# Finer-grained hand-over between the vector, tensor, scalar, DMA and gpsimd engines in the four-layer GNN kernel: per-group normalise and split, earlier source-row transposes, two-part table store

A Trainium2 kernel in raw Bass, reviewed for correctness before it was run.

## The reference

~~~python
import numpy as np
import jax
import jax.numpy as jnp
def _softmax(x, axis=-1):
    return jax.nn.softmax(x, axis=axis)
def _gelu(x):
    return jax.nn.gelu(x, approximate=True)
def _silu(x):
    return jax.nn.silu(x)
def _sigmoid(x):
    return jax.nn.sigmoid(x)
def _layernorm(x, axis=-1, eps=1e-05):
    m = jnp.mean(x, axis=axis, keepdims=True)
    v = jnp.var(x, axis=axis, keepdims=True)
    return (x - m) / jnp.sqrt(v + eps)
def _scatter_add(tgt, idx, src, axis=0):
    return tgt.at[idx].add(src)
def _segment_sum(src, seg, n):
    return jax.ops.segment_sum(src, seg, n)
kernel_name = 'mk_gnn_resnorm_d4_gnn_r8_37c6e9'
def setup_inputs(seed: int=0):
    np.random.seed(seed)
    _w = jnp.asarray
    def _rec_inputs():
        import jax
        import jax.numpy as jnp
        _gk = jax.random.key(seed)
        x = -0.0005121 + 1.001 * jax.random.normal(jax.random.fold_in(_gk, 1), (6250, 64), jnp.float32)
        src = jax.random.randint(jax.random.fold_in(_gk, 2), (200000,), 0, 6250, jnp.int32)
        dst = jnp.minimum((6250 * jax.random.uniform(jax.random.fold_in(_gk, 3), (200000,)) ** 2.0).astype(jnp.int32), 49999)
        _o = jnp.argsort(dst, stable=True)
        src = src[_o]
        dst = dst[_o]
        return (x, src, dst)
    x, src, dst = _rec_inputs()
    def _L0_gnn_setup():
        import jax, jax.numpy as jnp
        import numpy as np
        NUM_NODES = 6250
        NUM_EDGES = 100000
        IN_CH = 64
        OUT_CH = 64
        key = jax.random.key(seed)
        k1, k2, k3, k4 = jax.random.split(key, 4)
        x = jax.random.normal(k1, (NUM_NODES, IN_CH), dtype=jnp.float32)
        edge_index = jax.random.randint(k2, (2, NUM_EDGES), 0, NUM_NODES, dtype=jnp.int32)
        W = jax.random.normal(k3, (IN_CH, OUT_CH), dtype=jnp.float32) * 0.05
        b = jax.random.normal(k4, (OUT_CH,), dtype=jnp.float32) * 0.05
        return {'x': x, 'edge_index': edge_index, 'W': W, 'b': b}
    _L0_gnn_all = _L0_gnn_setup()
    _L0_gnn_in = {k: v for k, v in _L0_gnn_all.items() if k in ('W', 'b')}
    del _L0_gnn_all
    def _L1_gnn_setup():
        import jax, jax.numpy as jnp
        import numpy as np
        N_NODES = 6250
        N_EDGES = 125000
        D_IN = 64
        D_OUT = 64
        key = jax.random.key(seed)
        kx, ks, kd, ku, kv = jax.random.split(key, 5)
        x = jax.random.normal(kx, (N_NODES, D_IN), dtype=jnp.float32)
        src = jax.random.randint(ks, (N_EDGES,), 0, N_NODES)
        dst = jax.random.randint(kd, (N_EDGES,), 0, N_NODES)
        std = float(np.sqrt(2.0 / (D_IN + D_OUT)))
        U = jax.random.normal(ku, (D_OUT, D_IN), dtype=jnp.float32) * std
        V = jax.random.normal(kv, (D_OUT, D_IN), dtype=jnp.float32) * std
        return {'x': x, 'src': src, 'dst': dst, 'U': U, 'V': V}
    _L1_gnn_all = _L1_gnn_setup()
    _L1_gnn_in = {k: v for k, v in _L1_gnn_all.items() if k in ('U', 'V')}
    del _L1_gnn_all
    def _L2_gnn_setup():
        import jax, jax.numpy as jnp
        import numpy as np
        N_NODES = 12500
        N_EDGES = 200000
        F_IN = 64
        F_OUT = 64
        key = jax.random.key(seed)
        k1, k2, k3, k4 = jax.random.split(key, 4)
        x = jax.random.normal(k1, (N_NODES, F_IN), dtype=jnp.float32)
        edge_index = jax.random.randint(k2, (2, N_EDGES), 0, N_NODES, dtype=jnp.int64)
        lim = 1.0 / np.sqrt(2 * F_IN)
        W = jax.random.uniform(k3, (F_OUT, 2 * F_IN), minval=-lim, maxval=lim, dtype=jnp.float32)
        b = jax.random.uniform(k4, (F_OUT,), minval=-lim, maxval=lim, dtype=jnp.float32)
        return {'x': x, 'edge_index': edge_index, 'num_nodes': N_NODES, 'W': W, 'b': b}
    _L2_gnn_all = _L2_gnn_setup()
    _L2_gnn_in = {k: v for k, v in _L2_gnn_all.items() if k in ('W', 'b')}
    del _L2_gnn_all
    def _L3_gnn_setup():
        import jax, jax.numpy as jnp
        import numpy as np
        N, E, D = (6250, 100000, 64)
        key = jax.random.key(seed)
        ks = jax.random.split(key, 8)
        s = 1.0 / np.sqrt(2 * D)
        inp = {'node_emb': jax.random.normal(ks[0], (N, D), dtype=jnp.float32), 'edge_index': jax.random.randint(ks[1], (2, E), 0, N, dtype=jnp.int64), 'W1': jax.random.normal(ks[2], (2 * D, D), dtype=jnp.float32) * s, 'b1': jnp.zeros((D,), dtype=jnp.float32), 'W2': jax.random.normal(ks[3], (D, D), dtype=jnp.float32) * (1.0 / np.sqrt(D)), 'b2': jnp.zeros((D,), dtype=jnp.float32), 'Wg': jax.random.normal(ks[4], (D, D), dtype=jnp.float32) * (1.0 / np.sqrt(D)), 'bg': jnp.zeros((D,), dtype=jnp.float32)}
        return inp
    _L3_gnn_all = _L3_gnn_setup()
    _L3_gnn_in = {k: v for k, v in _L3_gnn_all.items() if k in ('W1', 'b1', 'W2', 'b2', 'Wg', 'bg')}
    del _L3_gnn_all
    return {'x': x, 'src': src, 'dst': dst, 'L0_gnn_W': _L0_gnn_in['W'], 'L0_gnn_b': _L0_gnn_in['b'], 'L1_gnn_U': _L1_gnn_in['U'], 'L1_gnn_V': _L1_gnn_in['V'], 'L2_gnn_W': _L2_gnn_in['W'], 'L2_gnn_b': _L2_gnn_in['b'], 'L3_gnn_W1': _L3_gnn_in['W1'], 'L3_gnn_b1': _L3_gnn_in['b1'], 'L3_gnn_W2': _L3_gnn_in['W2'], 'L3_gnn_b2': _L3_gnn_in['b2'], 'L3_gnn_Wg': _L3_gnn_in['Wg'], 'L3_gnn_bg': _L3_gnn_in['bg']}
def reference(x, src, dst, L0_gnn_W, L0_gnn_b, L1_gnn_U, L1_gnn_V, L2_gnn_W, L2_gnn_b, L3_gnn_W1, L3_gnn_b1, L3_gnn_W2, L3_gnn_b2, L3_gnn_Wg, L3_gnn_bg):
    import jax
    import jax.numpy as jnp
    def _L0_gnn_ref(x, edge_index, W, b):
        import jax, jax.numpy as jnp
        import numpy as np
        NUM_NODES = 6250
        NUM_EDGES = 100000
        IN_CH = 64
        OUT_CH = 64
        row, col = (edge_index[0], edge_index[1])
        deg = jax.ops.segment_sum(jnp.ones_like(col, dtype=jnp.float32), col, num_segments=NUM_NODES)
        deg_inv_sqrt = jnp.where(deg > 0, (deg + 1e-16) ** (-0.5), 0.0)
        norm = deg_inv_sqrt[row] * deg_inv_sqrt[col]
        msg = norm[:, None] * x[row]
        agg = jax.ops.segment_sum(msg, col, num_segments=NUM_NODES)
        return jax.nn.relu(agg @ W + b)
    def _L1_gnn_ref(x, src, dst, U, V):
        import jax, jax.numpy as jnp
        import numpy as np
        N_NODES = 6250
        N_EDGES = 125000
        D_IN = 64
        D_OUT = 64
        agg = jax.ops.segment_sum(x[src], dst, num_segments=x.shape[0])
        out = jax.nn.relu(jnp.einsum('nd,od->no', x, U) + jnp.einsum('nd,od->no', agg, V))
        return out
    def _L2_gnn_ref(x, edge_index, num_nodes, W, b):
        import jax, jax.numpy as jnp
        import numpy as np
        N_NODES = 12500
        N_EDGES = 200000
        F_IN = 64
        F_OUT = 64
        src = edge_index[0]
        dst = edge_index[1]
        agg = jax.ops.segment_sum(x[src], dst, num_segments=num_nodes)
        deg = jax.ops.segment_sum(jnp.ones((edge_index.shape[1],), dtype=x.dtype), dst, num_segments=num_nodes)
        agg = agg / jnp.maximum(deg, 1.0)[:, None]
        h = jnp.concatenate([agg, x], axis=-1)
        out = h @ W.T + b
        return out
    def _L3_gnn_ref(node_emb, edge_index, W1, b1, W2, b2, Wg, bg):
        import jax, jax.numpy as jnp
        import numpy as np
        src, dst = (edge_index[0], edge_index[1])
        pair_emb = jnp.concatenate([node_emb[src], node_emb[dst]], axis=-1)
        h = jax.nn.relu(pair_emb @ W1 + b1)
        interaction = h @ W2 + b2
        gate = jax.nn.sigmoid(interaction @ Wg + bg)
        gated = interaction * gate
        N = node_emb.shape[0]
        summed = jax.ops.segment_sum(gated, src, num_segments=N)
        counts = jax.ops.segment_sum(jnp.ones((src.shape[0],), dtype=gated.dtype), src, num_segments=N)
        pooled = summed / jnp.maximum(counts, 1.0)[:, None]
        return pooled
    edge_index = jnp.stack([src, dst])
    x = _layernorm(x + _L0_gnn_ref(x, edge_index, L0_gnn_W, L0_gnn_b), axis=-1)
    x = _layernorm(x + _L1_gnn_ref(x, src, dst, L1_gnn_U, L1_gnn_V), axis=-1)
    x = _layernorm(x + _L2_gnn_ref(x, edge_index, 6250, L2_gnn_W, L2_gnn_b), axis=-1)
    x = _layernorm(x + _L3_gnn_ref(x, edge_index, L3_gnn_W1, L3_gnn_b1, L3_gnn_W2, L3_gnn_b2, L3_gnn_Wg, L3_gnn_bg), axis=-1)
    return x
_drawn_inputs = setup_inputs
def setup_inputs(seed=0):
    import zlib
    import numpy as np
    out = dict(_drawn_inputs(seed))
    spreads = {'L3_gnn_b1': (0.0, 0.1), 'L3_gnn_b2': (0.0, 0.1), 'L3_gnn_bg': (0.0, 0.744)}
    factors = {}
    for name, (base, spread) in spreads.items():
        noise = np.random.default_rng([zlib.crc32(name.encode()), seed]).standard_normal(out[name].shape)
        drawn = base * np.exp(spread * noise) if base else spread * noise
        out[name] = jnp.asarray(drawn.astype(out[name].dtype))
    for name, factor in factors.items():
        out[name] = (out[name] * factor).astype(out[name].dtype)
    return out
~~~

## The kernel before

This version passed the check below.

Parts that the change does not touch are left out, as marked.

~~~python
from contextlib import ExitStack
import numpy as np
import concourse.bass as bass
from concourse import mybir
from concourse.alu_op_type import AluOpType as ALU
ACT = mybir.ActivationFunctionType
F32 = mybir.dt.float32
BF16 = mybir.dt.bfloat16
I32 = mybir.dt.int32
AX_X = mybir.AxisListType.X
P = 128
NODES = 6250
EDGES = 200000
D = 64
EPS = 1e-5
NT = -(-NODES // P)
NTP = NT + NT % 2
EG = -(-NTP // 8)
FULL = NODES // P
REST = NODES - FULL * P
ID_BITS = 13
LOG = 18
COLS = (1 << LOG) // P
COL_BITS = LOG - 7
ONE_BITS = 0x40000000
KEY_MASK = (1 << (2 * ID_BITS)) - 1
SENTINEL = float(np.uint32(ONE_BITS | KEY_MASK).view(np.float32))
EP = 125
EC = EDGES // EP
assert EP * EC == EDGES and EDGES < 1 << LOG and NODES < 1 << ID_BITS
LEVELS = 3
MCOLS = NT * P
CUT = [0, -(-NT // 2), NT]
MTILES = LEVELS * NT + 1
SKIP = 1 << 30
SC = 16
CHUNKS = -(-EDGES // (P * 2 * SC)) * 2 * SC
ROUNDS = CHUNKS // SC
HB = 8
G = 4
GROUPS = -(-EDGES // (P * G))
ITEMS = GROUPS + NT - 1
ITEMS += (-ITEMS) % 4
IC = ITEMS * G
ICB = -(-IC // P)
RING = 8
GLAG = 2
GR = -(-GROUPS // RING) * RING
SORT_X, SORT_Y = "x", "y"
def sort_plan():
    steps, cur = [], 0
    def add(kind, **how):
        nonlocal cur
        steps.append(dict(how, kind=kind, src=cur, dst=1 - cur))
        cur = 1 - cur
    def col(bit):
        return bit - COL_BITS if bit >= COL_BITS else bit
    for k in range(1, COL_BITS):
        for j in range(k - 1, -1, -1):
# ... lines 60 to 63 left out
    for k in range(COL_BITS + 1, LOG + 1):
        add("turn", bit=None)
        for j in range(k - 1, 6, -1):
            add("stage", stride=col(j), direction=col(k) if k < LOG else None, unflip=(j == k - 1))
        add("turn", bit=k if k < LOG else None)
        for j in range(6, -1, -1):
            add("stage", stride=j, direction=None, unflip=False)
    return steps
def build_gnn(nc, x_in, src_in, dst_in, w0, b0, u1, v1, w2l, b2l, w1, b1, w2, b2, wg, bg, out):
    plan = sort_plan()
    turns = [n for n, s in enumerate(plan) if s["kind"] == "turn"]
    last = len(plan)
    adj = nc.dram_tensor("adjacency", [MTILES * P, MCOLS], BF16).ap()
    adj_cells = adj.rearrange("a (b o) -> (a b) o", o=1)
    b_table = nc.dram_tensor("b_table", [NTP * P, D], F32).ap()
    src_rows = nc.dram_tensor("src_rows", [ICB * P, P], BF16).ap()
    with ExitStack() as ctx:
        def sb(name, shape, dt):
            return ctx.enter_context(nc.sbuf_tensor(name, shape, dt))
        def sem(name):
            return ctx.enter_context(nc.semaphore(name))
# ... lines 85 to 119 left out
        X = sb("X", [P, NTP, D], F32)
        AGG = sb("AGG", [P, NTP, D], F32)
# ... lines 122 to 152 left out
        BGT = ring(RING, G * D, F32).rearrange("p s (j f) -> p s j f", j=G)
        BT = ring(4, G * D, F32)
        AT = ring(4, 3 * D, BF16)
        SROW = ring(4, G * P, BF16)
        OT = ring(2, G * P, BF16)
        OS = ring(4, G * P, F32).rearrange("p s (j n) -> p s j n", j=G)
        SG = ring(2, G * D, F32).rearrange("p s (j f) -> p s j f", j=G)
        MG = ring(2, G * D, F32).rearrange("p s (j f) -> p s j f", j=G)
        H = ring(2, G * P, F32)
        srct = sb("srct", [P, 2, P], BF16)
        gidx = sb("gidx", [P, RING, G], I32)
        ps = ctx.enter_context(nc.psum_tensor("ps", [P, 8, 512], F32))
# ... lines 165 to 193 left out
        gidx_ready = sem("gidx_ready")
        src_turned = sem("src_turned")
        src_turned_copied = sem("src_turned_copied")
        sorted_step = sem("sorted_step")
        turned = sem("turned")
        turn_out = sem("turn_out")
        zeroed = sem("zeroed")
        cells_kept = sem("cells_kept")
        stored = [sem("stored0"), sem("stored1")]
        hot_ready = sem("hot_ready")
        hot_used = sem("hot_used")
        items_ready = sem("items_ready")
        item_copied = sem("item_copied")
        rows_landed = [sem(f"rows_landed{n}") for n in range(4)]
        rows_free = sem("rows_free")
        split_ready = sem("split_ready")
        agg_ready = sem("agg_ready")
        table_out = sem("table_out")
        srows_out = [sem("srows_out0"), sem("srows_out1")]
        srow_landed = [sem(f"srow_landed{n}") for n in range(4)]
        b_landed = [sem(f"b_landed{n}") for n in range(RING)]
        groups_landed = sem("groups_landed")
        rounds_landed = sem("rounds_landed")
        group_uses = sem("group_uses")
        at_ready = sem("at_ready")
# ... lines 219 to 230 left out
        class Seq:
            def __init__(self, eng, s):
                self.eng, self.s, self.n = eng, s, 0
            def done(self, ins):
                self.n += 1
                ins.then_inc(self.s, 1)
                return self.n
            def link(self, ins):
                self.done(ins)
# ... lines 240 to 243 left out
        def scan_ap(col, n):
            return col.to_broadcast([col.shape[0], n])
        def over_f(v):
            return v.unsqueeze(2).to_broadcast([P, v.shape[1], D])
        @block.vector
        def _(e):
# ... lines 250 to 309 left out
            S = keys[last % 2]
# ... lines 311 to 348 left out
            K = tmp_i
            q.link(e.tensor_scalar(K, sorted_y.bitcast(I32)[:, 0:CHUNKS], KEY_MASK, None, ALU.bitwise_and))
            I = keys[0].bitcast(I32)[:, 0:CHUNKS]
            J = keys[1].bitcast(I32)[:, 0:CHUNKS]
# ... lines 353 to 411 left out
            q.link(e.tensor_tensor_scan(srow[0:1, 2, 0:NT], scan_ap(ones[0:1, :], NT), srow[0:1, 1, 0:NT],
                                        0.0, ALU.mult, ALU.add))
            tile_ends = tile_tab[0:1, 0:NT]
            q.link(e.tensor_copy(tile_ends, srow[0:1, 2, 0:NT]))
# ... lines 416 to 419 left out
            q.link(e.tensor_scalar(need_tab[0:1, 0:whole], pair_ends, (P * SC).bit_length() - 1, None,
                                   ALU.logical_shift_right))
            q.link(e.tensor_scalar(srow[0:1, 5, 0:1], srow[0:1, 0, 1:2], float(LEVELS * ROUNDS - 1), None, ALU.mult))
            q.link(e.tensor_scalar(need_tab[:], need_tab[:], srow[0:1, 5, 0:1], 1.0, ALU.max, ALU.add))
            q.link(e.tensor_scalar(tile_ends, tile_ends, 9, None, ALU.logical_shift_right))
# ... lines 425 to 428 left out
            q.done(e.tensor_scalar(item_cmp[:], item_i[:], small[0:NT, 8:9], None, ALU.is_gt))
            q.link(e.tensor_tensor(small[0:NT, 9:10], small[0:NT, 8:9], part_f[0:NT, :], ALU.subtract))
            q.mark("item_cmp", e.tensor_scalar(group_cmp[:], item_i[0:NT - 1, 0:GR], small[0:NT - 1, 9:10], None,
                                               ALU.is_ge))
            e.wait_ge(item_tiles, 1)
            q.link(e.tensor_copy(tile_tab[0:1, 0:ITEMS], ps[0:1, 6, 0:ITEMS]))
            q.link(e.tensor_tensor(chunk_tab[:], item_i[0:1, :], tile_tab[0:1, 0:ITEMS], ALU.subtract))
            q.done(e.tensor_scalar(group_tab[0:1, 0:ITEMS], chunk_tab[:], 1.0, None, ALU.add))
            q.link(e.tensor_scalar(slot_tab[0:1, 0:ITEMS], chunk_tab[:], RING - 1, None, ALU.bitwise_and))
            q.done(e.tensor_scalar(chunk_tab[:], chunk_tab[:], float(G), None, ALU.mult))
            e.wait_ge(group_uses, 1)
            q.done(e.scalar_tensor_tensor(out=last_use[:], in0=ps[0:1, 5, 0:GR], scalar=1.0,
                                          in1=item_i[0:1, 0:GR], op0=ALU.add, op1=ALU.add))
            mark["items"] = q.n
            e.wait_ge(deg_root, 1)
            q.link(e.tensor_scalar(scale[:, 3, 0:NT], deg[:, 0, :], 0.0, None, ALU.is_gt))
            q.link(e.reciprocal(stat[:, 1, 0:NT], stat[:, 0, 0:NT]))
            q.link(e.tensor_tensor(scale[:, 0, 0:NT], stat[:, 1, 0:NT], scale[:, 3, 0:NT], ALU.mult))
            def split(v, rest):
                q.link(e.tensor_copy(x3[:, 0:NTP, 0:D], v))
                q.link(e.tensor_tensor(rest, v, x3[:, 0:NTP, 0:D], ALU.subtract))
                q.link(e.tensor_copy(x3[:, 0:NTP, D:2 * D], rest))
                q.link(e.tensor_tensor(rest, rest, x3[:, 0:NTP, D:2 * D], ALU.subtract))
                q.link(e.tensor_copy(x3[:, 0:NTP, 2 * D:], rest))
            def layernorm():
                q.link(e.tensor_reduce(stat[:, 0, :], X[:], AX_X, ALU.add))
                q.link(e.tensor_scalar(stat[:, 0, :], stat[:, 0, :], -1.0 / D, None, ALU.mult))
                q.link(e.tensor_tensor(X[:], X[:], over_f(stat[:, 0, :]), ALU.add))
                q.link(e.tensor_tensor(T1[:], X[:], X[:], ALU.mult))
                q.link(e.tensor_reduce(stat[:, 1, :], T1[:], AX_X, ALU.add))
                return q.done(e.tensor_scalar(stat[:, 1, :], stat[:, 1, :], 1.0 / D, EPS, ALU.mult, ALU.add))
            def normalise(n):
                e.wait_ge(root_ready, n)
                q.link(e.reciprocal(stat[:, 0, :], stat[:, 2, :]))
                q.link(e.tensor_tensor(X[:], X[:], over_f(stat[:, 0, :]), ALU.mult))
            e.wait_ge(x_landed, 32)
            e.wait_ge(fill_done, 1)
            for layer in range(3):
                if layer == 0:
                    q.link(e.tensor_tensor(T1[:], X[:], over_f(scale[:, 0, :]), ALU.mult))
                    split(T1[:], AGG[:])
                else:
                    split(X[:], AGG[:])
                for lev in range(1, LEVELS):
                    q.done(e.tensor_scalar(x3[:, lev * NT:(lev + 1) * NT, :], x3[:, 0:NT, :],
                                           float(256 ** lev), None, ALU.mult))
                q.done(e.memset(x3[:, LEVELS * NT, :], 0.0))
                if layer == 1:
                    e.wait_ge(src_turned_copied, ICB)
                q.done(e.memset(psf[:, 0:7 * 512], 0.0))
                mark[f"split{layer}"] = q.n
                e.wait_ge(agg_ready, layer + 1)
                if layer == 1:
                    q.done(e.tensor_copy(AGG[:, 0:NT, :], acc_ps))
                else:
                    sc = scale[:, 0 if layer == 0 else 1, 0:NT]
                    q.done(e.tensor_tensor(AGG[:, 0:NT, :], acc_ps, over_f(sc), ALU.mult))
                q.done(e.memset(AGG[:, NT:NTP, :], 0.0))
                mark[f"agg{layer}"] = q.n
                e.wait_ge(dve, q.n)
                for g in range(EG):
                    t0, t1 = 8 * g, min(8 * g + 8, NTP)
                    w = (t1 - t0) * D
                    n = layer * EG + g
                    if layer:
                        e.wait_ge(x_turned, n - EG + 1)
                        q.mark(f"xT{layer}_{g}", e.tensor_copy(xT[:, 0:w], ps[:, 2 + g % 2, 0:w]))
                    e.wait_ge(product, n + 1)
                    o = ps[:, 4 + g % 2, 0:w].rearrange("p (t f) -> p t f", f=D)
                    xs = X[:, t0:t1, :]
                    if layer == 1:
                        q.done(e.scalar_tensor_tensor(out=xs, in0=o, scalar=0.0, in1=xs, op0=ALU.max, op1=ALU.add))
                    else:
                        bb = bias[:, layer // 2, :].unsqueeze(1).to_broadcast([P, t1 - t0, D])
                        q.link(e.tensor_tensor(T1[:, t0:t1, :], o, bb, ALU.add))
                        if layer == 0:
                            q.done(e.scalar_tensor_tensor(out=xs, in0=T1[:, t0:t1, :], scalar=0.0, in1=xs,
                                                          op0=ALU.max, op1=ALU.add))
                        else:
                            q.done(e.tensor_tensor(xs, T1[:, t0:t1, :], xs, ALU.add))
                    mark[f"out{layer}_{g}"] = q.n
                e.wait_ge(dve, q.n)
                mark[f"var{layer}"] = layernorm()
                normalise(layer + 1)
                mark[f"x{layer}"] = q.n
            for g in range(EG):
                t0, t1 = 8 * g, min(8 * g + 8, NTP)
                w = (t1 - t0) * D
                e.wait_ge(pair_turned, g + 1)
                q.mark(f"pT_{g}", e.tensor_copy(xT[:, 0:w], ps[:, g % 2, 0:w]))
                e.wait_ge(pair_product, g + 1)
                q.done(e.tensor_copy(T1[:, t0:t1, :], ps[:, 2 + g % 2, 0:w].rearrange("p (t f) -> p t f", f=D)))
                q.mark(f"p_{g}", e.tensor_copy(AGG[:, t0:t1, :],
                                               ps[:, 4 + g % 2, 0:w].rearrange("p (t f) -> p t f", f=D)))
            e.wait_ge(dve, q.n)
            mark["b_rows"] = q.n
            e.wait_ge(table_out, 16)
            split(T1[:], AGG[:])
            q.done(e.memset(AGG[:], 0.0))
            q.done(e.memset(H[D:D + 1, :, :], 1.0))
            e.wait_ge(dve, q.n)
            mark["a_split"] = q.n
            def make_hot_t(i, rnd, s, first):
                e.wait_ge(srow_landed[s], 16 * rnd + 16)
                if not first:
                    e.wait_ge(h_ps_ready, i - 1)
                e.tensor_scalar(OT[:, s % 2, :], SROW[:, s, :], part_f[:, 0:1], None,
                                ALU.is_equal).then_inc(ot_ready, 1)
            def make_hot(i, s, first):
                if not first:
                    e.wait_ge(sum_ready, i - 3)
                for j in range(G):
                    ins = e.tensor_scalar(OS[:, s, j, :], iota_f[:], src_items[:, bass.ds(G * i + j, 1)],
                                          None, ALU.is_equal)
                ins.then_inc(os_ready, 1)
            def gated(i, u, first):
# ... lines 545 to 547 left out
                e.tensor_tensor(MG[:, u, :, :], SG[:, u, :, :],
                                ps[:, 2 + u, :].rearrange("p (j f) -> p j f", j=G)[:, :, 0:D],
                                ALU.mult).then_inc(gated_ready, 1)
            def add_sum(i, u):
                tile_reg = e.snap(e.value_load(tile_tab[0:1, bass.ds(i, 1)], min_val=0, max_val=NTP - 1))
                e.wait_ge(sum_ready, i + 1)
                e.wait_ge(sum_taken, i + 1)
                a = AGG[:, bass.ds(tile_reg, 1), :].rearrange("p a f -> p (a f)")
                e.tensor_tensor(a, a, ps[:, 4 + u, 0:D], ALU.add).then_inc(sum_taken, 1)
            e.sem_inc(sum_taken, 1)
            for i in range(4):
                make_hot_t(i, 0, i, i < 2)
# ... lines 560 to 563 left out
                make_hot(i, i, True)
            with e.Fori(1, ITEMS // 4) as r:
                for s in range(4):
                    i = 4 * r + s
# ... lines 568 to 570 left out
                    make_hot(i, s, False)
            for i in (ITEMS - 2, ITEMS - 1):
                gated(i, i % 2, False)
            for i in range(ITEMS - 3, ITEMS):
                add_sum(i, i % 2)
            e.wait_ge(sum_taken, ITEMS + 1)
            q.link(e.tensor_tensor(AGG[:], AGG[:], over_f(scale[:, 2, :]), ALU.mult))
            q.link(e.tensor_tensor(X[:], X[:], AGG[:], ALU.add))
            mark["var3"] = layernorm()
            normalise(4)
            mark["final"] = q.n
        @block.gpsimd
        def _(e):
            def const(ins):
                ins.then_inc(consts, 1)
            const(e.memset(ident[:], 0.0))
            const(e.memset(ones[:], 1.0))
            const(e.memset(T1[:], 0.0))
            const(e.memset(X[:], 0.0))
            const(e.memset(wb[:], 0.0))
# ... lines 591 to 596 left out
            const(e.iota(part_i[:], pattern=[[0, 8]], base=0, channel_multiplier=1))
            const(e.iota(item_i[:], pattern=[[1, ITEMS]], base=0, channel_multiplier=0))
            e.wait_ge(consts, 13)
            const(e.affine_select(out=ident[:], in_=ident[:], compare_op=ALU.not_equal, fill=1.0, base=0,
                                  pattern=[[-1, P]], channel_multiplier=1))
            e.wait_ge(dve, mark["ctl"])
            n_pairs = e.snap(e.value_load(ctl[0:1, 2:3], min_val=ROUNDS // 2, max_val=LEVELS * ROUNDS // 2))
            e.wait_ge(fill_done, 1)
            cells = cell[:].rearrange("p a b -> p (a b)")
            digits = digit[:].rearrange("p a b -> p (a b)")
            def store_round(pair, h, first):
                c0 = (2 * pair + h) * SC
                if not first:
                    e.wait_ge(stored[h], 16 * SC * pair)
                    e.sem_inc(rounds_landed, 1)
                e.tensor_copy(cell_r[:, h, :], cells[:, bass.ds(c0, SC)]).then_inc(cells_kept, 1)
                e.tensor_copy(digit_r[:, h, :], digits[:, bass.ds(c0, SC)]).then_inc(cells_kept, 1)
                e.wait_ge(cells_kept, 4 * pair + 2 * h + 2)
                e.sem_inc(passed, 1)
                for c in range(SC):
                    e.indirect_dma_start(
                        out=adj_cells, out_offset=bass.IndirectOffsetOnAxis(ap=cell_r[:, h, c:c + 1], axis=0),
                        in_=digit_r[:, h, c:c + 1], in_offset=None,
                        bounds_check=MTILES * P * MCOLS - 1, oob_is_err=False).then_inc(stored[h], 16)
            for h in range(2):
                store_round(0, h, True)
            with e.Fori(1, n_pairs) as pair:
                for h in range(2):
                    store_round(pair, h, False)
            for h in range(2):
                e.wait_ge(stored[h], 16 * SC * n_pairs)
                e.sem_inc(rounds_landed, 1)
            e.wait_ge(table_out, 16)
            e.wait_ge(dve, mark["a_split"])
            def gather_group(rnd, s, first):
                g = RING * rnd + s
                if not first or s >= GLAG:
                    e.wait_ge(b_landed[(s - GLAG) % RING], 16 * G * (rnd + (s >= GLAG)))
                    e.sem_inc(groups_landed, 1)
                e.tensor_copy(gidx[:, s, :], dst_i[:, bass.ds(G * g, G)]).then_inc(gidx_ready, 1)
                if not first:
                    used = e.snap(e.value_load(last_use[0:1, bass.ds(g - RING, 1)], min_val=1, max_val=ITEMS))
                    e.wait_ge(b_copied, used)
                e.wait_ge(gidx_ready, g + 1)
                e.sem_inc(passed, 1)
                for j in range(G):
                    e.indirect_dma_start(
                        out=BGT[:, s, j, :], out_offset=None, in_=b_table,
                        in_offset=bass.IndirectOffsetOnAxis(ap=gidx[:, s, j:j + 1], axis=0)
                    ).then_inc(b_landed[s], 16)
# ... lines 647 to 651 left out
            for s in range(RING - GLAG, RING):
                e.wait_ge(b_landed[s], 16 * G * (GR // RING))
                e.sem_inc(groups_landed, 1)
        @block.sync
        def _(e):
# ... lines 657 to 677 left out
            e.wait_ge(dve, mark["ctl"])
            fill_end = e.snap(e.value_load(ctl[0:1, 1:2], min_val=NT + 1, max_val=MTILES))
            e.wait_ge(zeroed, 16 * (NT + 1))
            with e.Fori(NT, fill_end) as r:
                fill(r)
            e.wait_ge(zeroed, 16 * (fill_end + 1))
            e.sem_inc(fill_done, 2)
            pairs = e.snap(e.value_load(ctl[0:1, 0:1], min_val=NTP // 2, max_val=MTILES // 2))
            e.wait_ge(dve, mark["items"])
            e.wait_ge(counted, 1)
            for layer in range(3):
                with e.Fori(0, pairs) as pr:
                    use = pr + layer * pairs
                    if layer == 0:
                        need = e.snap(e.value_load(need_tab[0:1, bass.ds(pr, 1)], min_val=1, max_val=LEVELS * ROUNDS))
                        e.wait_ge(rounds_landed, need)
                        e.sem_inc(passed, 1)
                    for h in range(4):
                        e.wait_ge(rows_free, 4 * use + h + 1)
                        lo, hi = CUT[h % 2] * P, CUT[h % 2 + 1] * P
                        e.dma_start(rows[:, h, 0:hi - lo], adj[bass.ds((2 * pr + h // 2) * P, P), lo:hi]
                                    ).then_inc(rows_landed[h], 16)
                if layer == 0:
                    for b in range(ICB):
                        e.wait_ge(src_turned_copied, b + 1)
                        e.dma_start(src_rows[b * P:(b + 1) * P, :], srct[:, b % 2, :]).then_inc(srows_out[b % 2], 16)
            e.wait_ge(dve, mark["b_rows"])
            e.dma_start(b_table.rearrange("(t p) f -> p t f", p=P), AGG[:]).then_inc(table_out, 16)
            for h in range(2):
                e.wait_ge(srows_out[h], 16 * ((ICB + 1 - h) // 2))
            e.wait_ge(dve, mark["a_split"])
            items_of_rows = src_rows[0:IC, :].rearrange("(i j) e -> i (j e)", j=G)
            def load_ids(i, s, first):
                if not first:
                    e.wait_ge(ot_ready, i - 3)
                e.dma_start(SROW[:, s, :], items_of_rows[bass.ds(i, 1), :].to_broadcast([P, G * P])
                            ).then_inc(srow_landed[s], 16)
            for s in range(4):
                load_ids(s, s, True)
            with e.Fori(1, ITEMS // 4) as rnd:
                for s in range(4):
                    load_ids(4 * rnd + s, s, False)
# ... lines 720 to 724 left out
        def _(e):
            e.wait_ge(weights_turned, 1)
            e.activation(wt[:], ps[:, 5, :].rearrange("p (a b) -> p a b", a=4), ACT.Copy).then_inc(weights_copied, 1)
            e.activation(w2t[:, 0:D], ps[0:D, 6, 0:D], ACT.Copy).then_inc(weights_copied, 1)
            for k, n in enumerate(turns):
                s = plan[n]
                if k == 0:
                    e.wait_ge(dve, mark["consts_dve"])
                for bank in (0, 2):
                    e.wait_ge(turned, 4 * k + bank + 1)
                    r = slice(bank * 512, bank * 512 + 512)
                    c = None if s["bit"] is None else s["bit"] - COL_BITS
                    ins = e.activation(keys[s["dst"]][:, r], turn_ps[:, r], ACT.Copy,
                                       scale=1.0 if c is None else sign[:, c:c + 1])
                ins.then_inc(turn_out, 1)
            e.wait_ge(dve, mark["deg_plus"])
            e.activation(stat[:, 0, 0:NT], stat[:, 2, 0:NT], ACT.Sqrt).then_inc(deg_root, 1)
            e.wait_ge(dve, mark["items"])
            with e.Fori(0, ITEMS // 4) as rnd:
                for s in range(4):
                    i = 4 * rnd + s
                    t = e.snap(e.value_load(tile_tab[0:1, bass.ds(i, 1)], min_val=0, max_val=NTP - 1))
                    c = e.snap(e.value_load(chunk_tab[0:1, bass.ds(i, 1)], min_val=0, max_val=CHUNKS - G))
                    e.activation(src_items[:, bass.ds(G * i, G)], src_f[:, bass.ds(c, G)], ACT.Identity,
                                 bias=t128[:, bass.ds(t, 1)]).then_inc(item_copied, 1)
            for layer in range(3):
                for g in range(EG):
                    n, w = layer * EG + g, (min(8 * g + 8, NTP) - 8 * g) * D
                    e.wait_ge(agg_turned, n + 1)
                    if n >= 2:
                        e.wait_ge(product, n - 1)
                    e.activation(aggT[:, g % 2, 0:w], ps[:, g % 2, 0:w], ACT.Copy).then_inc(aggT_copied, 1)
                e.wait_ge(dve, mark[f"var{layer}"])
                e.activation(stat[:, 2, :], stat[:, 1, :], ACT.Sqrt).then_inc(root_ready, 1)
                if layer == 0:
                    for b in range(ICB):
                        e.wait_ge(src_turned, b + 1)
                        if b >= 2:
                            e.wait_ge(srows_out[b % 2], 16 * (b // 2))
                        e.activation(srct[:, b % 2, :], ps[:, 6 + b % 2, 0:P], ACT.Copy
                                     ).then_inc(src_turned_copied, 1)
            def copy_part(i, u, first):
                t = e.snap(e.value_load(tile_tab[0:1, bass.ds(i, 1)], min_val=0, max_val=NTP - 1))
                if not first:
                    e.wait_ge(h_ps_ready, i - 3)
                e.activation(AT[:, u, :], x3[:, bass.ds(t, 1), :].rearrange("p a f -> p (a f)"), ACT.Copy
                             ).then_inc(at_ready, 1)
                g = e.snap(e.value_load(group_tab[0:1, bass.ds(i, 1)], min_val=0, max_val=GROUPS))
                slot = e.snap(e.value_load(slot_tab[0:1, bass.ds(i, 1)], min_val=0, max_val=RING - 1))
                e.wait_ge(groups_landed, g)
                e.activation(BT[:, u, :], BGT[:, bass.ds(slot, 1), :, :].rearrange("p s j f -> p (s j f)"), ACT.Copy
                             ).then_inc(b_copied, 1)
            def hidden(i, u, first):
# ... lines 778 to 781 left out
            def gate(i, u, first):
# ... lines 783 to 785 left out
                e.activation(SG[:, u, :, :], ps[:, 2 + u, :].rearrange("p (j f) -> p j f", j=G)[:, :, D:2 * D],
                             ACT.Sigmoid).then_inc(gate_ready, 1)
            e.wait_ge(dve, mark["a_split"])
            copy_part(0, 0, True)
            copy_part(1, 1, True)
            for i in range(4):
                hidden(i, i % 2, i < 2)
                copy_part(i + 2, (i + 2) % 4, i < 2)
                if i:
                    gate(i - 1, (i - 1) % 2, i < 3)
            with e.Fori(1, ITEMS // 4) as rnd:
                for s in range(4):
                    i = 4 * rnd + s
# ... lines 799 to 802 left out
            e.wait_ge(dve, mark["var3"])
            e.activation(stat[:, 2, :], stat[:, 1, :], ACT.Sqrt).then_inc(root_ready, 1)
        @block.tensor
        def _(e):
# ... lines 807 to 810 left out
            for n in range(4):
                e.transpose(ps[:, 5, n * P:(n + 1) * P], wb[:, 1 + n, :], ident[:])
            e.transpose(ps[0:D, 6, 0:D], w2cat[0:D, 0:D], ident[0:D, 0:D]).then_inc(weights_turned, 1)
            e.wait_ge(weights_copied, 2)
            e.matmul(ps[0:D + 1, 6, D:2 * D], w2t[:, :], wg_sb[:], start=True, stop=True).then_inc(gate_weights, 1)
# ... lines 816 to 830 left out
            for n, t in enumerate((keys[last % 2], keys[1 - last % 2])):
                if n:
                    e.wait_ge(dve, mark["turn_y0"])
                for m in range(COLS // P):
                    ins = e.transpose(turn_ps[:, m * P:(m + 1) * P], t[:, m * P:(m + 1) * P], ident[:])
                    if m % 4 == 3:
                        ins.then_inc(y_turned, 1)
            e.wait_ge(dve, mark["max_run"])
            e.transpose(ps[0:1, 4, P:2 * P], small[:, 6:7], ident[:]).then_inc(longest_row, 1)
            e.wait_ge(dve, mark["count_start"])
            with e.Fori(0, CHUNKS // (2 * HB)) as it:
# ... lines 842 to 849 left out
            e.wait_ge(hot_used, 2 + CHUNKS // HB)
            e.sem_inc(counted, 1)
            e.wait_ge(dve, mark["deg"])
            e.matmul(ps[0:1, 7, P:P + NT], ones[:, 0:1], deg[:, 1, :], start=True, stop=True).then_inc(tile_counts, 1)
            e.wait_ge(dve, mark["last_items"])
            e.matmul(ps[0:NT, 7, 192:193], srow[0:1, 4, 0:NT], ones[0:1, 0:1], start=True, stop=True
                     ).then_inc(last_item_col, 1)
            e.wait_ge(dve, mark["item_cmp"])
            e.matmul(ps[0:1, 6, 0:ITEMS], ones[0:NT, 0:1], item_cmp[:], start=True, stop=True).then_inc(item_tiles, 1)
            e.matmul(ps[0:1, 5, 0:GR], ones[0:NT - 1, 0:1], group_cmp[:], start=True, stop=True).then_inc(group_uses, 1)
            pairs = e.snap(e.value_load(ctl[0:1, 0:1], min_val=NTP // 2, max_val=MTILES // 2))
            weights = [(wb[:, 0, :], None), (wt[:, 1, :], wt[:, 0, :]), (wt[:, 2, :], wt[:, 3, :])]
            for layer in range(3):
                e.wait_ge(dve, mark[f"split{layer}"])
                with e.Fori(0, pairs) as pr:
                    use = pr + layer * pairs
                    for h in range(4):
                        e.wait_ge(rows_landed[h], 16 * use + 16)
                        for t in range(CUT[h % 2], CUT[h % 2 + 1]):
                            c = (t - CUT[h % 2]) * P
                            for k in range(3):
                                ins = e.matmul(acc_ps[:, t, :], rows[:, h, c:c + P],
                                               x3[:, bass.ds(2 * pr + h // 2, 1), k * D:(k + 1) * D]
                                               .rearrange("p a f -> p (a f)"),
                                               start=False, stop=False, skip_group_check=True)
                        ins.then_inc(rows_free, 1)
                e.wait_ge(rows_free, 4 * (layer + 1) * pairs + 4)
                e.sem_inc(agg_ready, 1)
                e.wait_ge(dve, mark[f"agg{layer}"])
                wa, wx = weights[layer]
                for g in range(EG):
                    n, t0, t1 = layer * EG + g, 8 * g, min(8 * g + 8, NTP)
                    if g >= 2:
                        e.wait_ge(aggT_copied, n - 1)
                    for k, t in enumerate(range(t0, t1, 2)):
                        ins = e.transpose(ps[:, g % 2, k * P:(k + 1) * P],
                                          AGG[:, t:t + 2, :].rearrange("p a f -> p (a f)"), ident[:])
                    ins.then_inc(agg_turned, 1)
                    if layer:
                        for k, t in enumerate(range(t0, t1, 2)):
                            ins = e.transpose(ps[:, 2 + g % 2, k * P:(k + 1) * P],
                                              X[:, t:t + 2, :].rearrange("p a f -> p (a f)"), ident[:])
                        ins.then_inc(x_turned, 1)
                    e.wait_ge(aggT_copied, n + 1)
                    if layer:
                        e.wait_ge(dve, mark[f"xT{layer}_{g}"])
                    if g >= 2:
                        e.wait_ge(dve, mark[f"out{layer}_{g - 2}"])
                    for k in range((t1 - t0) // 2):
                        o = ps[:, 4 + g % 2, k * P:(k + 1) * P]
                        ins = e.matmul(o, aggT[:, g % 2, k * P:(k + 1) * P], wa, start=True, stop=not layer)
                        if layer:
                            ins = e.matmul(o, xT[:, k * P:(k + 1) * P], wx, start=False, stop=True)
                    ins.then_inc(product, 1)
                if layer == 0:
                    for b in range(ICB):
                        if b >= 2:
                            e.wait_ge(src_turned_copied, b - 1)
                        else:
                            e.wait_ge(item_copied, ITEMS)
                        e.transpose(ps[:, 6 + b % 2, 0:P], src_items[:, b * P:(b + 1) * P], ident[:]
                                    ).then_inc(src_turned, 1)
            e.wait_ge(dve, mark["x2"])
            for g in range(EG):
                t0, t1 = 8 * g, min(8 * g + 8, NTP)
                if g >= 2:
                    e.wait_ge(dve, mark[f"pT_{g - 2}"])
                for k, t in enumerate(range(t0, t1, 2)):
                    ins = e.transpose(ps[:, g % 2, k * P:(k + 1) * P],
                                      X[:, t:t + 2, :].rearrange("p a f -> p (a f)"), ident[:])
                ins.then_inc(pair_turned, 1)
                e.wait_ge(dve, mark[f"pT_{g}"])
                if g >= 2:
                    e.wait_ge(dve, mark[f"p_{g - 2}"])
                for k in range((t1 - t0) // 2):
                    for w in range(2):
                        ins = e.matmul(ps[:, 2 + 2 * w + g % 2, k * P:(k + 1) * P], xT[:, k * P:(k + 1) * P],
                                       wb[:, 5 + w, :], start=True, stop=True)
                ins.then_inc(pair_product, 1)
            def hidden(i, rnd, s, first):
# ... lines 930 to 938 left out
                for j in range(G):
                    ins = e.matmul(ps[0:D, u, j * P:(j + 1) * P], BT[:, s, j * D:(j + 1) * D], ident[:], start=False,
                                   stop=(j == G - 1), skip_group_check=True)
                ins.then_inc(h_ps_ready, 1)
# ... lines 943 to 950 left out
            def sum_edges(i, s, first):
# ... lines 952 to 959 left out
                ins.then_inc(sum_ready, 1)
            e.wait_ge(dve, mark["a_split"])
            for i in range(4):
                hidden(i, 0, i, i < 2)
# ... lines 964 to 976 left out
_INS = ["x", "src", "dst", "L0_gnn_W", "L0_gnn_b", "L1_gnn_U", "L1_gnn_V", "L2_gnn_W", "L2_gnn_b",
        "L3_gnn_W1", "L3_gnn_b1", "L3_gnn_W2", "L3_gnn_b2", "L3_gnn_Wg", "L3_gnn_bg"]
def kernel(**inputs):
# ... lines 980 to 985 left out
    for name in _INS:
        a = _np.ascontiguousarray(inputs[name])
        arrays[f"in_{name}_dram"] = a
        args.append(nc.dram_tensor(f"in_{name}_dram", a.shape, _mybir.dt.from_np(a.dtype), kind="ExternalInput").ap())
    args.append(nc.dram_tensor("out_0_dram", (NODES, D), _mybir.dt.float32, kind="ExternalOutput").ap())
# ... lines 991 to 994 left out
~~~

## The change

The change shortens the serial stretches between layers. The vector engine normalises and splits X in groups of eight tiles and releases tile pairs to the tensor engine through `pairs_split`, so aggregation matmuls start while later groups are still being split. The source-row transposes move ahead of layer 0, and the PSUM clear moves to the start of each layer. At the pair stage, transposes start per normalised group, the table is stored in two pieces, and the gathers and id loads no longer wait for the final split.

~~~diff
--- before.py
+++ after.py
@@ -45,9 +45,8 @@
 ICB = -(-IC // P)
 RING = 8
 GLAG = 2
 GR = -(-GROUPS // RING) * RING
-SORT_X, SORT_Y = "x", "y"
 def sort_plan():
     steps, cur = [], 0
     def add(kind, **how):
         nonlocal cur
@@ -205,9 +204,9 @@
         items_ready = sem("items_ready")
         item_copied = sem("item_copied")
         rows_landed = [sem(f"rows_landed{n}") for n in range(4)]
         rows_free = sem("rows_free")
-        split_ready = sem("split_ready")
+        pairs_split = sem("pairs_split")
         agg_ready = sem("agg_ready")
         table_out = sem("table_out")
         srows_out = [sem("srows_out0"), sem("srows_out1")]
         srow_landed = [sem(f"srow_landed{n}") for n in range(4)]
@@ -443,41 +442,50 @@
             e.wait_ge(deg_root, 1)
             q.link(e.tensor_scalar(scale[:, 3, 0:NT], deg[:, 0, :], 0.0, None, ALU.is_gt))
             q.link(e.reciprocal(stat[:, 1, 0:NT], stat[:, 0, 0:NT]))
             q.link(e.tensor_tensor(scale[:, 0, 0:NT], stat[:, 1, 0:NT], scale[:, 3, 0:NT], ALU.mult))
-            def split(v, rest):
-                q.link(e.tensor_copy(x3[:, 0:NTP, 0:D], v))
-                q.link(e.tensor_tensor(rest, v, x3[:, 0:NTP, 0:D], ALU.subtract))
-                q.link(e.tensor_copy(x3[:, 0:NTP, D:2 * D], rest))
-                q.link(e.tensor_tensor(rest, rest, x3[:, 0:NTP, D:2 * D], ALU.subtract))
-                q.link(e.tensor_copy(x3[:, 0:NTP, 2 * D:], rest))
+            def split(src, t0, t1):
+                v, rest = src[:, t0:t1, :], AGG[:, t0:t1, :]
+                q.link(e.tensor_copy(x3[:, t0:t1, 0:D], v))
+                q.link(e.tensor_tensor(rest, v, x3[:, t0:t1, 0:D], ALU.subtract))
+                q.link(e.tensor_copy(x3[:, t0:t1, D:2 * D], rest))
+                q.link(e.tensor_tensor(rest, rest, x3[:, t0:t1, D:2 * D], ALU.subtract))
+                q.link(e.tensor_copy(x3[:, t0:t1, 2 * D:], rest))
+            def group_tiles(g):
+                return 8 * g, min(8 * g + 8, NTP)
             def layernorm():
                 q.link(e.tensor_reduce(stat[:, 0, :], X[:], AX_X, ALU.add))
                 q.link(e.tensor_scalar(stat[:, 0, :], stat[:, 0, :], -1.0 / D, None, ALU.mult))
                 q.link(e.tensor_tensor(X[:], X[:], over_f(stat[:, 0, :]), ALU.add))
                 q.link(e.tensor_tensor(T1[:], X[:], X[:], ALU.mult))
                 q.link(e.tensor_reduce(stat[:, 1, :], T1[:], AX_X, ALU.add))
                 return q.done(e.tensor_scalar(stat[:, 1, :], stat[:, 1, :], 1.0 / D, EPS, ALU.mult, ALU.add))
-            def normalise(n):
+            def inverse_root(n):
                 e.wait_ge(root_ready, n)
                 q.link(e.reciprocal(stat[:, 0, :], stat[:, 2, :]))
-                q.link(e.tensor_tensor(X[:], X[:], over_f(stat[:, 0, :]), ALU.mult))
+            def normalise(t0, t1):
+                q.link(e.tensor_tensor(X[:, t0:t1, :], X[:, t0:t1, :], over_f(stat[:, 0, t0:t1]), ALU.mult))
             e.wait_ge(x_landed, 32)
             e.wait_ge(fill_done, 1)
             for layer in range(3):
                 if layer == 0:
+                    e.wait_ge(src_turned_copied, ICB)
+                q.link(e.memset(psf[:, 0:7 * 512], 0.0))
+                if layer == 0:
                     q.link(e.tensor_tensor(T1[:], X[:], over_f(scale[:, 0, :]), ALU.mult))
-                    split(T1[:], AGG[:])
                 else:
-                    split(X[:], AGG[:])
+                    inverse_root(layer)
+                for g in range(EG):
+                    if layer:
+                        normalise(*group_tiles(g))
+                    split(X if layer else T1, *group_tiles(g))
+                    if g < EG - 1:
+                        e.sem_inc(pairs_split, 4)
                 for lev in range(1, LEVELS):
                     q.done(e.tensor_scalar(x3[:, lev * NT:(lev + 1) * NT, :], x3[:, 0:NT, :],
                                            float(256 ** lev), None, ALU.mult))
-                q.done(e.memset(x3[:, LEVELS * NT, :], 0.0))
-                if layer == 1:
-                    e.wait_ge(src_turned_copied, ICB)
-                q.done(e.memset(psf[:, 0:7 * 512], 0.0))
-                mark[f"split{layer}"] = q.n
+                q.link(e.memset(x3[:, LEVELS * NT, :], 0.0))
+                e.sem_inc(pairs_split, MTILES // 2 - 4 * (EG - 1))
                 e.wait_ge(agg_ready, layer + 1)
                 if layer == 1:
                     q.done(e.tensor_copy(AGG[:, 0:NT, :], acc_ps))
                 else:
@@ -508,10 +516,12 @@
                             q.done(e.tensor_tensor(xs, T1[:, t0:t1, :], xs, ALU.add))
                     mark[f"out{layer}_{g}"] = q.n
                 e.wait_ge(dve, q.n)
                 mark[f"var{layer}"] = layernorm()
-                normalise(layer + 1)
-                mark[f"x{layer}"] = q.n
+            inverse_root(3)
+            for g in range(EG):
+                normalise(*group_tiles(g))
+                mark[f"x2_{g}"] = q.n
             for g in range(EG):
                 t0, t1 = 8 * g, min(8 * g + 8, NTP)
                 w = (t1 - t0) * D
                 e.wait_ge(pair_turned, g + 1)
@@ -521,10 +531,10 @@
                 q.mark(f"p_{g}", e.tensor_copy(AGG[:, t0:t1, :],
                                                ps[:, 4 + g % 2, 0:w].rearrange("p (t f) -> p t f", f=D)))
             e.wait_ge(dve, q.n)
             mark["b_rows"] = q.n
-            e.wait_ge(table_out, 16)
-            split(T1[:], AGG[:])
+            e.wait_ge(table_out, 32)
+            split(T1, 0, NTP)
             q.done(e.memset(AGG[:], 0.0))
             q.done(e.memset(H[D:D + 1, :, :], 1.0))
             e.wait_ge(dve, q.n)
             mark["a_split"] = q.n
@@ -576,9 +586,10 @@
             e.wait_ge(sum_taken, ITEMS + 1)
             q.link(e.tensor_tensor(AGG[:], AGG[:], over_f(scale[:, 2, :]), ALU.mult))
             q.link(e.tensor_tensor(X[:], X[:], AGG[:], ALU.add))
             mark["var3"] = layernorm()
-            normalise(4)
+            inverse_root(4)
+            normalise(0, NTP)
             mark["final"] = q.n
         @block.gpsimd
         def _(e):
             def const(ins):
@@ -625,10 +636,9 @@
                     store_round(pair, h, False)
             for h in range(2):
                 e.wait_ge(stored[h], 16 * SC * n_pairs)
                 e.sem_inc(rounds_landed, 1)
-            e.wait_ge(table_out, 16)
-            e.wait_ge(dve, mark["a_split"])
+            e.wait_ge(table_out, 32)
             def gather_group(rnd, s, first):
                 g = RING * rnd + s
                 if not first or s >= GLAG:
                     e.wait_ge(b_landed[(s - GLAG) % RING], 16 * G * (rnd + (s >= GLAG)))
@@ -684,8 +694,11 @@
             e.sem_inc(fill_done, 2)
             pairs = e.snap(e.value_load(ctl[0:1, 0:1], min_val=NTP // 2, max_val=MTILES // 2))
             e.wait_ge(dve, mark["items"])
             e.wait_ge(counted, 1)
+            for b in range(ICB):
+                e.wait_ge(src_turned_copied, b + 1)
+                e.dma_start(src_rows[b * P:(b + 1) * P, :], srct[:, b % 2, :]).then_inc(srows_out[b % 2], 16)
             for layer in range(3):
                 with e.Fori(0, pairs) as pr:
                     use = pr + layer * pairs
                     if layer == 0:
@@ -696,17 +709,15 @@
                         e.wait_ge(rows_free, 4 * use + h + 1)
                         lo, hi = CUT[h % 2] * P, CUT[h % 2 + 1] * P
                         e.dma_start(rows[:, h, 0:hi - lo], adj[bass.ds((2 * pr + h // 2) * P, P), lo:hi]
                                     ).then_inc(rows_landed[h], 16)
-                if layer == 0:
-                    for b in range(ICB):
-                        e.wait_ge(src_turned_copied, b + 1)
-                        e.dma_start(src_rows[b * P:(b + 1) * P, :], srct[:, b % 2, :]).then_inc(srows_out[b % 2], 16)
+            b_tiles = b_table.rearrange("(t p) f -> p t f", p=P)
+            e.wait_ge(dve, mark["p_3"])
+            e.dma_start(b_tiles[:, 0:32, :], AGG[:, 0:32, :]).then_inc(table_out, 16)
             e.wait_ge(dve, mark["b_rows"])
-            e.dma_start(b_table.rearrange("(t p) f -> p t f", p=P), AGG[:]).then_inc(table_out, 16)
+            e.dma_start(b_tiles[:, 32:NTP, :], AGG[:, 32:NTP, :]).then_inc(table_out, 16)
             for h in range(2):
                 e.wait_ge(srows_out[h], 16 * ((ICB + 1 - h) // 2))
-            e.wait_ge(dve, mark["a_split"])
             items_of_rows = src_rows[0:IC, :].rearrange("(i j) e -> i (j e)", j=G)
             def load_ids(i, s, first):
                 if not first:
                     e.wait_ge(ot_ready, i - 3)
@@ -746,8 +757,13 @@
                     t = e.snap(e.value_load(tile_tab[0:1, bass.ds(i, 1)], min_val=0, max_val=NTP - 1))
                     c = e.snap(e.value_load(chunk_tab[0:1, bass.ds(i, 1)], min_val=0, max_val=CHUNKS - G))
                     e.activation(src_items[:, bass.ds(G * i, G)], src_f[:, bass.ds(c, G)], ACT.Identity,
                                  bias=t128[:, bass.ds(t, 1)]).then_inc(item_copied, 1)
+            for b in range(ICB):
+                e.wait_ge(src_turned, b + 1)
+                if b >= 2:
+                    e.wait_ge(srows_out[b % 2], 16 * (b // 2))
+                e.activation(srct[:, b % 2, :], ps[:, 6 + b % 2, 0:P], ACT.Copy).then_inc(src_turned_copied, 1)
             for layer in range(3):
                 for g in range(EG):
                     n, w = layer * EG + g, (min(8 * g + 8, NTP) - 8 * g) * D
                     e.wait_ge(agg_turned, n + 1)
@@ -755,15 +771,8 @@
                         e.wait_ge(product, n - 1)
                     e.activation(aggT[:, g % 2, 0:w], ps[:, g % 2, 0:w], ACT.Copy).then_inc(aggT_copied, 1)
                 e.wait_ge(dve, mark[f"var{layer}"])
                 e.activation(stat[:, 2, :], stat[:, 1, :], ACT.Sqrt).then_inc(root_ready, 1)
-                if layer == 0:
-                    for b in range(ICB):
-                        e.wait_ge(src_turned, b + 1)
-                        if b >= 2:
-                            e.wait_ge(srows_out[b % 2], 16 * (b // 2))
-                        e.activation(srct[:, b % 2, :], ps[:, 6 + b % 2, 0:P], ACT.Copy
-                                     ).then_inc(src_turned_copied, 1)
             def copy_part(i, u, first):
                 t = e.snap(e.value_load(tile_tab[0:1, bass.ds(i, 1)], min_val=0, max_val=NTP - 1))
                 if not first:
                     e.wait_ge(h_ps_ready, i - 3)
@@ -856,14 +865,20 @@
                      ).then_inc(last_item_col, 1)
             e.wait_ge(dve, mark["item_cmp"])
             e.matmul(ps[0:1, 6, 0:ITEMS], ones[0:NT, 0:1], item_cmp[:], start=True, stop=True).then_inc(item_tiles, 1)
             e.matmul(ps[0:1, 5, 0:GR], ones[0:NT - 1, 0:1], group_cmp[:], start=True, stop=True).then_inc(group_uses, 1)
+            e.wait_ge(item_copied, ITEMS)
+            for b in range(ICB):
+                if b >= 2:
+                    e.wait_ge(src_turned_copied, b - 1)
+                e.transpose(ps[:, 6 + b % 2, 0:P], src_items[:, b * P:(b + 1) * P], ident[:]
+                            ).then_inc(src_turned, 1)
             pairs = e.snap(e.value_load(ctl[0:1, 0:1], min_val=NTP // 2, max_val=MTILES // 2))
             weights = [(wb[:, 0, :], None), (wt[:, 1, :], wt[:, 0, :]), (wt[:, 2, :], wt[:, 3, :])]
             for layer in range(3):
-                e.wait_ge(dve, mark[f"split{layer}"])
                 with e.Fori(0, pairs) as pr:
                     use = pr + layer * pairs
+                    e.wait_ge(pairs_split, pr + (layer * (MTILES // 2) + 1))
                     for h in range(4):
                         e.wait_ge(rows_landed[h], 16 * use + 16)
                         for t in range(CUT[h % 2], CUT[h % 2 + 1]):
                             c = (t - CUT[h % 2]) * P
@@ -900,19 +915,11 @@
                         ins = e.matmul(o, aggT[:, g % 2, k * P:(k + 1) * P], wa, start=True, stop=not layer)
                         if layer:
                             ins = e.matmul(o, xT[:, k * P:(k + 1) * P], wx, start=False, stop=True)
                     ins.then_inc(product, 1)
-                if layer == 0:
-                    for b in range(ICB):
-                        if b >= 2:
-                            e.wait_ge(src_turned_copied, b - 1)
-                        else:
-                            e.wait_ge(item_copied, ITEMS)
-                        e.transpose(ps[:, 6 + b % 2, 0:P], src_items[:, b * P:(b + 1) * P], ident[:]
-                                    ).then_inc(src_turned, 1)
-            e.wait_ge(dve, mark["x2"])
             for g in range(EG):
                 t0, t1 = 8 * g, min(8 * g + 8, NTP)
+                e.wait_ge(dve, mark[f"x2_{g}"])
                 if g >= 2:
                     e.wait_ge(dve, mark[f"pT_{g - 2}"])
                 for k, t in enumerate(range(t0, t1, 2)):
                     ins = e.transpose(ps[:, g % 2, k * P:(k + 1) * P],
~~~

## The check

The check is the build for the chip, then a run in the instruction-level simulator with its race detector on. The run must end, and the outputs must be finite and agree with the reference within bounds. The ways it can end:

A. it passes
B. a data race: two accesses to the same memory (SBUF, PSUM or DRAM) that nothing orders, a PSUM bank conflict among them
C. a semaphore race: a wait that different increments can meet, or an increment or clear that is not ordered with a wait and can change what the wait sees
D. deadlock or hang: instructions wait on each other for ever, whether the build finds the cycle, the simulator stops, or the run times out
E. NaN or inf turns up in an output or on the way
F. wrong values: finite, but they differ from the reference by more than the check allows
G. a read of memory that was never written or still holds another tile's data, or an access out of bounds
H. the build refuses the kernel: no space, an operand or instruction that the hardware rules do not allow, or a check of the builder such as low-precision accumulation
I. the chip stops the program with an error

## The review, before the run

Numbers used: NT=49, NTP=50, EG=7, MTILES=148, ITEMS=440, ICB=14.

**`pairs_split` counts.** The vector engine adds 4 after each of groups 0 to 5, which makes 24. It then adds `MTILES // 2 - 4 * (EG - 1)` = 50, so each layer adds exactly 74.
- PE waits for `pr + (layer * (MTILES // 2) + 1)`. In layer L the first pair needs 74L+1, which only that layer's first increment can give, even when `pairs` is below 74.
- After group g the value admits pairs up to 4g+3, that is tiles up to 8g+7, which are exactly the tiles split.
- Tiles 48 and 49 fall in pair 24, which needs the final increment. Tile 49 is written by group 6 and again by the level-1 scaling, and that increment follows both.
- Each `sem_inc` follows a `q.link`. The final memset was changed from `done` to `link`, so the two scalings before it are covered by the count. Only the vector engine increments this semaphore.

**x3 while PE reads it.** Later groups write higher tiles. The scalings only read tiles 0–48 and write 49–146. The next layer's split comes after `agg_ready`, so no write reaches a tile PE may still read.

**PSUM banks 0–6.** `q.link(e.memset(psf[:, 0:7 * 512], 0.0))` now opens the layer.
- Layer 0: it follows `e.wait_ge(src_turned_copied, ICB)`, so PE's transposes into banks 6 and 7 and ACT's reads of them are over.
- Layers 1 and 2: the last `product` wait implies PE's `aggT_copied` wait, so ACT's reads of banks 0 and 1 are done. The vector engine's own reads end at `e.wait_ge(dve, q.n)`.
- The zeroed accumulators keep `start=False`, so added or overwritten gives the same sum. The Trainium skill's PSUM page names zero as the safe seed.

**Earlier source-row transposes.** They overwrite `ps[0:1, 6, 0:ITEMS]`. PE waits `item_copied` ≥ 440, ACT copies items only after `mark["items"]`, and that mark follows the read of bank 6. PE's b−1 wait and ACT's `srows_out` wait protect the two-slot rotation as before. The sync, ACT and PE loops form no cycle: `counted` precedes the transposes on PE, and sync has issued the fills by then.

**Normalise.** `inverse_root(1..3)` and `inverse_root(4)` match four `root_ready` increments. X is rewritten only after the previous `product`. `x2_g` is marked after a linked write, and PE waits for it before transposing that group. Banks 0 and 1 were released by the layer-2 `aggT_copied` waits.

**Table store.** `p_3` covers tiles 0–31, exactly the slice `AGG[:, 0:32, :]`. Copies for groups 4–6 write 32–49, so they are disjoint from the DMA in flight. The two DMAs write disjoint `b_table` rows. Both waits are for 32, the full total, so neither DMA can satisfy them alone. AGG is reused as `rest` only after that wait.

**Removed `a_split` waits.** This is the least trusted place. Gathers into BGT now start after `table_out` 32, and SROW loads start after `b_rows`. In that window the vector engine reads T1 and writes x3 tiles 0–49, AGG and one row of H.
- BGT and SROW come from `ring`, whose storage is in omitted lines. Only an overlap with T1 would hurt, since x3, AGG and H stay live alongside the rings later anyway.
- T1 is cleared as a whole tile by gpsimd and is scratch for `layernorm`, which reads as separate storage, but no shown line proves it.
- Earlier users such as `rows` or the sort keys are finished before `b_rows`.
- `last_use` reaches gpsimd through sync's `b_rows` wait and the table DMA, which is a sound chain.
- ACT still waits `a_split` before consuming, and the vector engine waits `srow_landed`.

**Build.** The removed marks `split*` and `x*` have no visible reader left, and the semaphore count is unchanged. `SORT_X` and `SORT_Y` have no visible use. All slices, including the two-tile last group, have matching shapes.

**Numerics.** The same operations run on the same elements in the same per-element order. Padding is treated as before.

Chances: A 87%, B 5%, C 1%, D 2%, E 0.5%, F 2%, G 1%, H 1%, I 0.5%.

Forecast: A

## The result

The version passed the check.

## Which parts matter

Each of these was run through the same check:

- the change without its part at lines 700 to 765 (from `if layer == 0:`) of the kernel before: deadlocked ("DeadlockException: Deadlock detected! / simulate(): machine quiescent with 39 timeline(s) still parked — deadlock: /   core 0 I-1124: parked on SemWait { wait: SyncWait { sync_type: semaphore, id: 128, ant_name: Some("src_turned_copied"), wait_mode: sem_ge_imm, wait_value: Some(14), wait_reg: None }, receive_overhead_ns: 7 }")

## Why

The version passed, so the question is what orders each thing that was moved. One run with a part left out decides one of these; the rest is argued from the printed lines and, where lines are left out, from the pass itself.

**Source-row transposes.** They now come before layer 0 on all engines. PE transposes into banks 6 and 7, ACT copies out, sync stores, and the vector engine clears banks 0 to 6 only after `e.wait_ge(src_turned_copied, ICB)`, with ICB = 14. The chain that feeds this wait needs `mark["items"]`, `item_copied`, `counted` and `srows_out`, and nothing the vector engine does after the wait.

The run without lines 700 to 765 shows what depends on ACT's place. That range holds ACT's new copy loop and the removal of its old one, so ACT copies only after `e.wait_ge(dve, mark[f"var{layer}"])` of layer 0. In code order, the vector engine's wait for 14 stands at the top of layer 0 and its `var0` work stands far below it. ACT stands even earlier, at the first `agg_turned` wait. PE has passed its transposes for b = 0 and 1 and stands before layer 0 at `e.wait_ge(src_turned_copied, b - 1)` with b = 2. PE waits for ACT's first copy, and ACT waits for a layer-0 transpose that PE reaches only later. The reported wait on `src_turned_copied` with value 14 fits the vector engine; sync's early loop would already stop at 1. The same range also holds the removal of sync's old store loop and of its `a_split` wait, and the split of the table store. Without that split `table_out` would reach only 16 against waits for 32, but the reported stop comes earlier.

**`pairs_split`.** Each layer adds 6 × 4 + 50 = 74. PE waits for `pr + (layer * (MTILES // 2) + 1)`. After each group g from 0 to 5 the value admits pairs up to 4g + 3, hence tiles up to 8g + 7, all of them split. A final increment smaller than 50 would leave the last possible pair waiting when `pairs` is 74. Using `pairs` as the stride on one side only would break the later layers whenever `pairs` is below 74 (neither was run).

**Increment after completed work.** `sem_inc` stands apart from the writes it announces. The Trainium skill's page on PSUM says a sequencer-only increment is no completion signal. Here a `q.link`, taken to wait for its own write although the end of its body is left out, precedes each one, and the final memset was changed from `done` to `link`. Keeping `done` would have let PE read scaled tiles that were not yet written (not run).

**PSUM clear.** It now opens each layer and is linked, so it is done before that layer's first `pairs_split` increment. In layers 1 and 2 the previous layer's last `product` implies that ACT has emptied banks 0 and 1, and `e.wait_ge(dve, q.n)` closes the vector engine's own reads.

**Table store.** `mark["p_3"]` covers groups 0 to 3, tiles 0 to 31, the slice stored first. Later copies write tiles 32 to 49. The gpsimd engine, before it gathers from the table, and the vector engine, before it reuses AGG, both wait for the full 32. A wait for 16 could have been met by increments from the two DMAs mixed (not run).

**Earlier gathers and id loads.** They no longer wait for `a_split`. ACT still waits for that mark before it reads BGT, and the vector engine still waits for `srow_landed`. Safety also needs the rings not to share bytes with T1 or anything else live in that window. The lines that place the rings are left out, so the pass with the race detector on is the evidence there, not a printed line.

## On a chip

No run on a chip is shown, so real DMA timing and any gain in speed stay open. The accumulators rely on `start=False` over cleared banks; the PSUM page of the Trainium skill says a seed of zero is safe on trn2 whatever the old written-bits hold, so that point should carry over.

## The review in hindsight

The forecast was right. Two sound steps, which no run tested singly, were the count "24. It then adds `MTILES // 2 - 4 * (EG - 1)` = 50", matched to PE's wait pair by pair, and the note that the final memset became a `link`.

The review rightly marked the removed `a_split` waits as least trusted and said that no shown line proves the storage separate.

One check was thin: "The sync, ACT and PE loops form no cycle". It did not weigh the vector engine's `e.wait_ge(src_turned_copied, ICB)`, which now stands before layer 0, and supported the claim mainly with `counted` and the fills. What matters is that ACT's copy loop stands before its first `agg_turned` and `var0` waits. The run with that part left out deadlocks; by code order the cycle is between PE and ACT alone, two of the loops the check names, and the vector engine waits behind it. The conclusion was still correct.

## What to carry to other kernels

When a producer and consumer chain is moved earlier, place every engine's piece of it in code order and check that none still stands behind a wait that depends on the new, earlier waiter; here, by code order, one engine's loop left in its old place was enough to deadlock. When one hand-over mark becomes a counter raised by stand-alone increments, check that each increment follows a wait that covers the writes it announces or, for the engine's own compute writes, an explicit drain. Then check that each pass adds exactly the stride the consumer uses, even when the consumer's loop runs fewer trips.
